# A change to a kernel

A Trainium2 kernel in raw Bass. Each change is traced through the code before it is run; then its result is given, and at the end why.

## The inputs

From the reference program:

~~~python
kernel_name = 'mk_xattn_ffn_d2_seqx_r4_a445f1'
~~~

The reference program's inputs, by name, type and shape:

~~~text
x: float32 [16, 128, 256]
ctx_1024: float32 [16, 128, 256]
mask_BxS2_if1: int32 [16, 128]
L0_xattn_igate_w: float32 [8, 768]
L0_xattn_igate_b: float32 [8]
L0_xattn_fgate_w: float32 [8, 768]
L0_xattn_fgate_b: float32 [8]
L0_xattn_ln_scale: float32 [256]
L0_ffn_w_gate: int32 [768, 256]
L0_ffn_w_up: int32 [768, 256]
L0_ffn_w_down: int32 [256, 768]
L1_xattn_W: float32 [256, 256]
L1_xattn_diagonal: float32 [256]
L1_ffn_w1_w: float32 [1024, 256]
L1_ffn_w1_s: float32 [1024]
L1_ffn_w2_w: float32 [1024, 256]
L1_ffn_w2_s: float32 [1024]
L1_ffn_h1_w: float32 [1024, 1024]
L1_ffn_h1_s: float32 [1024]
L1_ffn_h2_w: float32 [1024, 1024]
L1_ffn_h2_s: float32 [1024]
L1_ffn_w3_w: float32 [256, 1024]
L1_ffn_w3_s: float32 [256]
~~~

## The kernel

This version passes the check below. Parts that the changes do not touch are left out, as marked.

~~~python
from contextlib import ExitStack
import concourse.bass as bass
from concourse import mybir
from concourse.alu_op_type import AluOpType as ALU
ACT = mybir.ActivationFunctionType
F32 = mybir.dt.float32
F32R = mybir.dt.float32r
BF16 = mybir.dt.bfloat16
I32 = mybir.dt.int32
U16 = mybir.dt.uint16
AX = mybir.AxisListType
P = 128
NB, S, D = 16, 128, 256
NH, DH = 8, 32
KD = D // P
Q = 4
G = NB // Q
GT = Q * S
HB = 768
MB = HB // P
HD = 1024
MD = HD // P
VW = DH + 1
PVW = 3 * VW
UN = 2 * Q
RA = 3 + 3 * Q
MOVES = 16 * 6
MASKED = 1e30
BIG = 3e38
SCALE_B = 1.0 / 127.0
RS_DH = float(DH) ** -0.5
NEG = -10000.0
EXP_ONLY, EXP_AND_LN, SILU = 0, 6, 18
EPS = 1e-6
CONSTS = 16 * 10
NRAW = 2 * G
W_ALL = 2 * KD * HD + MD * D + 2 * MD * HD
# ... lines 38 to 41 left out
FLAG_BUFS = 4
FLAG_ITEMS = G * FLAG_BUFS
FLAG_W = W_ALL // FLAG_ITEMS
RING = 2
ITEMS_G = 3 * MD + 2
class Chain:
    def __init__(self, eng, sem, per, index):
        self.eng, self.sem, self.per, self.base, self.n = eng, sem, per, index * per, 0
    def step(self, ins):
        ins.then_inc(self.sem, 1)
        self.n += 1
    def settle(self):
        self.eng.wait_ge(self.sem, self.base + self.n)
    def settle_apart(self):
        self.settle()
        self.eng.sem_inc(self.sem, 1)
        self.n += 1
    def start_apart(self):
        self.eng.sem_inc(self.sem, 1)
        self.n += 1
    def end(self):
        assert self.n == self.per, (self.n, self.per)
def two_layers(nc, x_in, ctx_in, ctxT_in, mask_in, gw_in, gb_in, lns_in, l0gu_in, l0d_in, xaw_in, diag_in,
               w_all_in, s_cols_in, s3_in, ident_in, tri_in, ones_rows_in, out):
    es = ExitStack()
    base = [(nc.sbuf_base + 63) // 64 * 64]
    sizes = {F32: 4, F32R: 4, I32: 4, BF16: 2, U16: 2}
    def place(at, name, shape, dt):
        n = sizes[dt]
        for d in shape[1:]:
            n *= d
        t = nc.alloc_sbuf_tensor_at(name, shape, dt, offset=at[0])
        at[0] += (n + 31) // 32 * 32
        return t
    def sem(name):
        return es.enter_context(nc.semaphore(name))
    with es:
# ... lines 79 to 91 left out
        assert rawd_at[0] <= base[0]
        xT = place(base, "xT", [P, 2, 2, KD, GT], F32R)
        xn = place(base, "xn", [P, Q, D], F32)
        stage_at = [base[0]]
        stage = place(base, "stage", [P, 2, HD], F32)
        kstC = place([stage_at[0]], "kstC", [P, 2, KD, GT], F32)
        silD = place(stage_at, "silD", [P, 2, GT], F32)
        h32 = place(stage_at, "h32", [P, 2, GT], F32)
        xaw = place(base, "xaw", [P, 2, KD, D], F32R)
        idf = place(base, "idf", [P, P], F32)
        idb = place(base, "idb", [P, P], BF16)
        tri = place(base, "tri", [P, Q, S], BF16)
        lns = place(base, "lns", [P, D], F32)
        s3 = place(base, "s3", [P, D], F32)
        st6 = place(base, "st6", [P, Q, 6], F32)
        mv = place(base, "mv", [P, Q, 2], F32)
        ve = place(base, "ve", [P, Q], F32)
        rstd = place(base, "rstd", [P, Q], F32)
        mhalf = place(base, "mhalf", [P, Q], F32)
        h6 = place(base, "h6", [P, 6], F32)
        hmv = place(base, "hmv", [P, 2, 2], F32)
        hve = place(base, "hve", [P, 2], F32)
        hrs = place(base, "hrs", [P, 2], F32)
        hnm = place(base, "hnm", [P, 2], F32)
        hnb = place(base, "hnb", [P, 2], F32)
        mone = place(base, "mone", [P, 1], F32)
        scol = place(base, "scol", [P, 4, MD], F32)
        diag = place(base, "diag", [P, KD], F32)
        facc = place(base, "facc", [P, 2 * G + FLAG_ITEMS], F32)
        fsum = place(base, "fsum", [P, 2], F32)
        onec = place(base, "onec", [P, 1], F32)
# ... lines 123 to 134 left out
        V = place(r1, "V", [P, 2, Q, NH + 2, VW], F32)
# ... lines 136 to 158 left out
        a3 = [r2b[0]]
# ... lines 160 to 162 left out
        NR = NH * Q
        gi = place(a3, "gi", [NR, S], F32)
        gf = place(a3, "gf", [NR, S], F32)
        gb = place(a3, "gb", [NR, 2], F32)
        fab = place(a3, "fab", [NR, S], F32)
        fmn = place(a3, "fmn", [NR, S], F32)
        fl = place(a3, "fl", [NR, S], F32)
        one_r = place(a3, "one_r", [NR, S], F32)
        cs = place(a3, "cs", [NR, S], F32)
        Z = place(a3, "Z", [NR, 2, S], F32)
        zr = place(a3, "zr", [NR, 2, S], F32)
        zp = place(a3, "zp", [NR, 3, 2, S], BF16)
        Er = place(a3, "Er", [NR, S], F32)
        ET = place(a3, "ET", [P, 2, NR], F32)
        hm = place(a3, "hm", [P, 2, NH, DH], F32)
        graw = place(a3, "graw", [P, 3 * KD, 2 * NH], F32)
        gsum = place(a3, "gsum", [P, KD, 2 * NH], F32)
        assert a3[0] <= nc.sbuf_usable_end, a3[0]
        b3 = [r2b[0]]
        hB = place(b3, "hB", [P, 2, MB, GT], F32R)
        silB = place(b3, "silB", [P, 2, GT], F32)
        hfB = place(b3, "hfB", [P, 2, GT], F32)
        assert b3[0] <= nc.sbuf_usable_end, b3[0]
        ps = es.enter_context(nc.psum_tensor("ps", [P, 8, GT], F32))
        TR, EX, QK, PV = 0, 2, 4, 6
        GB, UB, OB = 2, 4, 6
        PJ, SCB, ATB = 2, 4, 5
# ... lines 190 to 204 left out
        def tr_bank(c):
            return ps[:, TR + c, :]
        def move_rows(sp, u):
            for part in range(3):
                sp.dma_start(Rr[part:part + 1, u, :, :, :, :], zp[:, part, 0, :]).then_inc(s["z_moved"], 16)
                sp.dma_start(Lr[3 + part * Q:3 + part * Q + Q, u, :, :, :], zp[:, part, 1, :])\
                    .then_inc(s["z_moved"], 16)
        block = es.enter_context(nc.Block())
        @block.sync
        def _(sp):
            sp.dma_start(x[:, 0:Q, :], x_in[0:Q].rearrange("b s d -> s b d")).then_inc(s["x_first"], 16)
            sp.dma_start(idf[:, :], ident_in).then_inc(s["ident_ld"], 16)
            sp.dma_start(kstA[:, :, :], ctxT_in[:, :, 0:GT]).then_inc(ctxT_ld[0], 16)
            sp.dma_start(graw[:, :, :], gw_in).then_inc(s["gw_ld"], 16)
            sp.dma_start(x[:, Q:2 * Q, :], x_in[Q:2 * Q].rearrange("b s d -> s b d")).then_inc(s["x_second"], 16)
# ... lines 220 to 228 left out
            sp.wait_ge(s["klo_done"], 1)
            sp.dma_start(kstA[:, :, :], ctxT_in[:, :, GT:2 * GT]).then_inc(ctxT_ld[1], 16)
            sp.wait_ge(s["const_set"], 3)
            def values(g, u):
                for q in range(Q):
                    sp.dma_start(V[:, u, q, 0:NH, 0:DH],
                                 ctx_in[Q * g + q].rearrange("t (h d) -> t h d", d=DH)).then_inc(v_ld[u], 16)
            def queries_in(g, u, q):
                if q == 0:
                    sp.wait_ge(s["xlo_done"], KD * (g + 1))
                    sp.wait_ge(s["xhi_done"], KD * (g + 1))
                sp.wait_ge(s["qk_done"], UN * g + 2 * q + 2)
                for j in range(Q):
                    sp.dma_start(Qb[DH * j:DH * j + DH, q % 2, :, :, j, :].bitcast(F32),
                                 xT[DH * j:DH * j + DH, u, :, :, q * S:(q + 1) * S].bitcast(F32))\
                        .then_inc(qb_ld[q % 2], 16)
            def gates_in(g):
                sp.wait_ge(s["gate_copied"], g + 1)
                sp.dma_start(gi[:, :], gsb[0:NH, :].rearrange("h (q t) -> h q t", q=Q)).then_inc(s["gate_moved"], 16)
                sp.dma_start(gf[:, :], gsb[NH:2 * NH, :].rearrange("h (q t) -> h q t", q=Q))\
                    .then_inc(s["gate_moved"], 16)
            def lead_in(g, u):
                values(g, u)
                queries_in(g, u, 0)
                sp.wait_ge(s["z_ready"], g + 1)
                move_rows(sp, u)
                queries_in(g, u, 1)
# ... lines 256 to 275 left out
                    if u == 0:
                        lead_in(gn, 1 - u)
                    else:
                        with sp.If(i < 1):
                            lead_in(gn, 1 - u)
            for u in range(2):
                sp.dma_start(kstC[:, u, :, :], ctxT_in[:, :, u * GT:(u + 1) * GT]).then_inc(ctxT_ld[u], 16)
            sp.wait_ge(s["flag_sums"], 1)
            sp.wait_ge(s["pv_done"], NB + 2)
            with sp.Fori(0, G) as g:
                for m in range(FLAG_BUFS):
                    sp.wait_ge(s["flag_used"], FLAG_BUFS * g + m + 1)
                    sp.dma_start(looked[:, m, :], w_all_in[:, bass.ds((FLAG_BUFS * g + m) * FLAG_W, FLAG_W)])\
                        .then_inc(flag_ld[m], 16)
            with sp.Fori(0, 2) as i:
                for u in range(2):
# ... lines 292 to 294 left out
                    for q in range(Q):
                        sp.dma_start(V[:, u, q, 0:NH, 0:DH],
                                     ctx_in[Q * g + q].rearrange("t (h d) -> t h d", d=DH))\
                            .then_inc(v_ld[u], 16)
# ... lines 299 to 311 left out
                    def block_in(dst, src):
                        nonlocal n
                        if n < RING:
                            sp.wait_ge(s["d_out"], Q * g + 1)
                        else:
                            sp.wait_ge(s["d_pre"], 3 * MD * g + n - RING + 1)
                        sp.dma_start(dst, src).then_inc(ring_ld[n % RING], 16)
                        n += 1
# ... lines 320 to 330 left out
        def _(pool):
            own = [0]
            def step(ins):
                ins.then_inc(s["pool_own"], 1)
                own[0] += 1
            def settle():
                pool.wait_ge(s["pool_own"], own[0])
            pool.sem_inc(s["xA_done"], 2)
            step(nc.gpsimd.memset(mhalf[:, :], -0.5))
            step(nc.gpsimd.memset(mone[:, :], -1.0))
            step(nc.gpsimd.memset(gw[:, :, :, :].bitcast(F32), 0.0))
            nc.gpsimd.memset(Qb[:, 0, :, :, :, :].bitcast(F32), 0.0).then_inc(s["const_set"], 1)
            pool.wait_ge(s["gw_ld"], 16)
            step(nc.gpsimd.tensor_tensor(gsum[:, :, :], graw[:, KD:2 * KD, :], graw[:, 2 * KD:3 * KD, :], ALU.add))
            settle()
            W = 2 * NH
            step(nc.gpsimd.tensor_copy(gw[:, 0, 0:KD, 0:W], graw[:, 0:KD, :]))
            step(nc.gpsimd.tensor_copy(gw[:, 0, KD:2 * KD, 0:W], gsum[:, :, :]))
            settle()
            nc.gpsimd.tensor_tensor(gw[:, 1, 0:KD, 0:W], graw[:, 0:KD, :], gw[:, 0, 0:KD, 0:W], ALU.subtract)\
# ... lines 351 to 353 left out
            def inv_root(n):
                pool.wait_ge(s["mv_ready"], n + 1)
                nc.gpsimd.tensor_tensor(rstd[:, :], ve[:, :], mhalf[:, :], ALU.pow).then_inc(s["rstd_ready"], 1)
            def k_lo(n, kst, u):
                pool.wait_ge(s["khi_done"], n + 1)
                nc.gpsimd.tensor_tensor(kT[:, u, 1, :, :], kst, kT[:, u, 0, :, :], ALU.subtract)\
                    .then_inc(s["klo_done"], 1)
# ... lines 361 to 365 left out
            def pieces(i, u):
                gu = (slice(None), bass.ds(i, 1), u)
                pool.dma_start(l0[:, 0, bass.ds(i, 1), u, :], l0gu_in[gu]).then_inc(s["hi_ld"], 16)
                pool.dma_start(rawgu[:, bass.ds(i, 1), u, :], l0gu_in[gu]).then_inc(s["hi_ld"], 16)
                if u == 0:
                    pool.dma_start(xaw[:, 0, bass.ds(i, 1), :], xaw_in[:, bass.ds(i, 1), :]).then_inc(s["hi_ld"], 16)
                    pool.dma_start(rawx[:, bass.ds(i, 1), :], xaw_in[:, bass.ds(i, 1), :]).then_inc(s["hi_ld"], 16)
                else:
                    m = bass.ds(i * (MB // 2), MB // 2)
                    pool.dma_start(l0d[:, 0, m, :], l0d_in[:, m, :]).then_inc(s["hi_ld"], 16)
                    pool.dma_start(rawd[:, bass.ds(i, 1), :, :].rearrange("p a m w -> p (a m) w"), l0d_in[:, m, :])\
                        .then_inc(s["hi_ld"], 16)
            pieces(0, 0)
            def lows(i, u):
                nc.gpsimd.tensor_tensor(l0[:, 1, bass.ds(i, 1), u, :], rawgu[:, bass.ds(i, 1), u, :],
                                        l0[:, 0, bass.ds(i, 1), u, :], ALU.subtract).then_inc(s["l0_lo"], 1)
                if u == 0:
                    nc.gpsimd.tensor_tensor(xaw[:, 1, bass.ds(i, 1), :], rawx[:, bass.ds(i, 1), :],
                                            xaw[:, 0, bass.ds(i, 1), :], ALU.subtract).then_inc(s["l0_lo"], 1)
                else:
                    m = bass.ds(i * (MB // 2), MB // 2)
                    nc.gpsimd.tensor_tensor(l0d[:, 1, m, :], rawd[:, bass.ds(i, 1), :, :],
                                            l0d[:, 0, m, :], ALU.subtract).then_inc(s["l0_lo"], 1)
            def h_root(b, par):
                pool.wait_ge(s["hstat_ready"], b + 1)
                c = slice(par, par + 1)
                nc.gpsimd.tensor_tensor(hnm[:, c], hmv[:, par, 0:1], mone[:, :], ALU.mult).then_inc(s["root_own"], 1)
                nc.gpsimd.tensor_tensor(hrs[:, c], hve[:, c], mhalf[:, 0:1], ALU.pow).then_inc(s["root_own"], 1)
                pool.wait_ge(s["root_own"], 2 * b + 2)
                nc.gpsimd.tensor_tensor(hnb[:, c], hnm[:, c], hrs[:, c], ALU.mult).then_inc(s["hrs_ready"], 1)
            def h_add(b, par):
                h = hm[:, par, :, :].rearrange("p h d -> p (h d)")
                pool.wait_ge(s["hn_done"], b + 1)
                nc.gpsimd.tensor_tensor(h, h, lns[:, :], ALU.mult).then_inc(s["scaled"], 1)
                pool.wait_ge(s["scaled"], b + 1)
                pool.sem_inc(s["pool_x"], 1)
                nc.gpsimd.tensor_tensor(x[:, b, :], x[:, b, :], h, ALU.add).then_inc(s["xA_done"], 1)
            with pool.Fori(0, 2) as i:
                for u in range(2):
                    g = 2 * i + u
                    gn = g + 1 if u == 0 else G // 2
                    b0 = Q * g
                    if u == 0:
                        with pool.If(i > 0):
                            h_root(2 * Q - 1, 1)
                            k_lo(G - 1, kstA[:, :, :], 1)
                            h_add(2 * Q - 2, 0)
                    else:
                        h_root(b0 - 1, 1)
                        with pool.If(i < 1):
                            k_lo(2, kstA[:, :, :], 0)
                        h_add(b0 - 2, 0)
                    h_root(b0, 0)
                    if u == 0:
                        inv_root(g + 2)
                        with pool.If(i > 0):
                            h_add(2 * Q - 1, 1)
                    else:
                        with pool.If(i < 1):
                            inv_root(3)
                        h_add(b0 - 1, 1)
                    pool.wait_ge(s["hi_ld"], 64 * (g + 1))
                    lows(i, u)
                    h_root(b0 + 1, 1)
                    h_add(b0, 0)
                    if u == 0:
                        pieces(i, 1)
                    else:
                        with pool.If(i < 1):
                            pieces(1, 0)
                    h_root(b0 + 2, 0)
                    h_add(b0 + 1, 1)
            h_root(NB - 1, 1)
            h_add(NB - 2, 0)
            h_add(NB - 1, 1)
            inv_root(G + 1)
            pool.wait_ge(s["xA_done"], NB + 2)
            for u in range(2):
                k_lo(G + u, kstC[:, u, :, :], u)
            for k in range(MD):
                pool.dma_start(h1[:, k, :], w_all_in[:, SEC_H1 + k * HD:SEC_H1 + (k + 1) * HD])\
                    .then_inc(s["h1_ld"], 16)
            with pool.Fori(0, G) as g:
                inv_root(g + G + 2)
            pool.wait_ge(s["flag_sums"], 2)
            pool.dma_start(w1[:, :, :], w_all_in[:, SEC_W1:SEC_W2].rearrange("p (k f) -> p k f", k=KD))\
                .then_inc(s["w_ld"], 16)
            pool.dma_start(w2[:, :, :], w_all_in[:, SEC_W2:SEC_W3].rearrange("p (k f) -> p k f", k=KD))\
                .then_inc(s["w_ld"], 16)
            pool.dma_start(w3[:, :, :], w_all_in[:, SEC_W3:SEC_H1].rearrange("p (k f) -> p k f", k=MD))\
                .then_inc(s["w_ld"], 16)
# ... lines 457 to 471 left out
            with pool.Fori(0, 2) as i:
                for u in range(2):
# ... lines 474 to 480 left out
                    for q in range(Q):
                        pool.wait_ge(s["xD_done"], 2 + Q * g + q + 1)
                        pool.dma_start(out[Q * g + q], x[:, Q * g + q, :]).then_inc(s["out_done"], 16)
            pool.wait_ge(s["out_done"], 16 * NB)
        @block.tensor
        def _(pe):
# ... lines 487 to 491 left out
            def turn_x(n, first=False):
                pe.wait_ge(s["xn_ready"], n + 1)
                if not first:
                    pe.wait_ge(s["xlo_done"], KD * n)
                for c in range(KD):
                    for q in range(Q):
                        last = nc.tensor.transpose(ps[:, TR + c, q * S:(q + 1) * S], xn[:, q, c * P:(c + 1) * P],
                                                   idf[:, :])
                last.then_inc(s["tr_done"], 1)
            def three(o, lhs, rhs, first, last, weight_moves=False):
                mm(o, lhs(0), rhs(0), start=first, stop=False)
                mm(o, lhs(0), rhs(1), start=False, stop=False)
                return mm(o, lhs(1), rhs(0), start=False, stop=last)
            def two(o, lhs, rhs, first, last, weight_moves=False):
                mm(o, lhs(0), rhs(0), start=first, stop=False)
                if weight_moves:
                    return mm(o, lhs(1), rhs(0), start=False, stop=last)
                return mm(o, lhs(0), rhs(1), start=False, stop=last)
            def gates(g, u):
                pe.wait_ge(s["klo_done"], g + 1)
                pe.wait_ge(s["xlo_done"], KD * (g + 1))
                for c in range(2 * KD):
                    src = (lambda p, c=c: xT[:, u, p, c, :]) if c < KD else (lambda p, c=c: kT[:, u, p, c - KD, :])
                    last = three(tr_bank(0), lambda p, c=c: gw[:, p, c, :], src, c == 0, c == 2 * KD - 1)
                last.then_inc(s["gate_done"], 1)
            def turn_e(g):
                pe.wait_ge(s["er_ready"], g + 1)
                pe.sem_inc(s["pe_own"], 1)
                nc.tensor.transpose(ps[:, TR + 1, 0:NR], Er[:, :], idf[0:NR, 0:NR]).then_inc(s["er_turned"], 1)
            def expo(g, u, k):
                q, quad = k // 2, k % 2
                n = UN * g + k
                if k == 0:
                    pe.wait_ge(s["z_moved"], MOVES * (g + 1))
                pe.wait_ge(s["d_ready"], n + 1)
                mm(ps[:, EX + quad, :], Lr[:, u, quad, q, :], Rr[:, u, :, quad, q, :],
                   start=True, stop=False)
                mm(ps[:, EX + quad, :], idb[:, :], tri[:, :, :], start=False, stop=True)\
                    .then_inc(s["expo_done"], 1)
            def qk(g, u, k):
                q, quad = k // 2, k % 2
                n = UN * g + k
                if quad == 0:
                    pe.wait_ge(qb_ld[q % 2], 64 * (2 * g + q // 2 + 1))
                pe.wait_ge(s["c_ready"], n + 1)
                three(ps[:, QK + quad, :], lambda p: kT[:, u, p, quad, q * S:(q + 1) * S],
                      lambda p: Qb[:, q % 2, p, quad, :, :], True, True).then_inc(s["qk_done"], 1)
            def pv(b, par, nth, q):
                if q == 0:
                    pe.wait_ge(v_ld[par], 16 * Q * nth)
                pe.wait_ge(s["pv_used"], b + 1)
                for quad in range(2):
                    pe.wait_ge(s["c_ready"], 2 * b + quad + 3)
                    for j in range(Q):
                        h = Q * quad + j
                        last = mm(ps[:, PV + quad, j * PVW:(j + 1) * PVW], Cts[q % 2][:, quad, j, :],
                                  V[:, par, q, h:h + 3, :], start=True, stop=True)
                last.then_inc(s["pv_done"], 1)
# ... lines 550 to 579 left out
                    def ahead():
                        pe.wait_ge(s["gate_copied"], gn + 1)
                        pe.wait_ge(s["et_ready"], gn + 1)
                        turn_x(g + 2 if u == 0 else 3)
# ... lines 584 to 590 left out
            pv(NB - 1, 1, 2, Q - 1)
            pe.wait_ge(s["pv_used"], NB + 1)
            pe.wait_ge(s["l0_lo"], NRAW)
            pe.wait_ge(s["flag_ready"], 1)
# ... lines 595 to 612 left out
                        def down(q, ks):
                            for k in ks:
                                if q == 0:
                                    pe.wait_ge(s["hlo_ready"], MB * g + k + 3)
                                last = by(ps[:, OB + q % 2, 0:D], lambda p: hB[:, p, k, q * S:(q + 1) * S],
                                          lambda p: l0d[:, p, k, :], k == 0, k == MB - 1, weight_moves=True)
                            if k == MB - 1:
                                last.then_inc(s["down_done"], 1)
# ... lines 621 to 631 left out
            with pe.Else():
                stage_b(False)
            pe.wait_ge(s["xB_done"], NB + 2)
            def keys(g, u):
                pe.wait_ge(s["klo_done"], G + g + 1)
                for m in range(KD):
                    pe.wait_ge(s["qrc_done"], KD * g + m + 1)
                    for c in range(KD):
                        last = three(ps[:, PJ + m, :], lambda p: xaw[:, p, c, m * P:(m + 1) * P],
                                     lambda p: kT[:, u, p, c, :], c == 0, c == KD - 1)
                    last.then_inc(s["kr_done"], 1)
            def queries(g, u):
                pe.wait_ge(s["xlo_done"], KD * (2 * G + g + 1))
                for m in range(KD):
                    pe.wait_ge(s["krc_done"], KD * g + m + 1)
                    for c in range(KD):
                        last = three(ps[:, PJ + m, :], lambda p: xaw[:, p, c, m * P:(m + 1) * P],
                                     lambda p: xT[:, u, p, c, :], c == 0, c == KD - 1)
                    last.then_inc(s["qr_done"], 1)
# ... lines 651 to 655 left out
            with pe.Fori(0, 2) as i:
                for u in range(2):
# ... lines 658 to 678 left out
                    for q in range(Q):
                        mm(ps[:, OB + q // 2, (q % 2) * D:(q % 2 + 1) * D].rearrange("p (h d) -> p h d", d=DH),
                           alT[:, q, :], V[:, u, q, 0:NH, 0:DH], start=True, stop=True).then_inc(s["av_done"], 1)
            pe.wait_ge(s["xC_done"], NB + 2)
            pe.wait_ge(s["w_ld"], 48)
            pe.wait_ge(s["h1_ld"], 16 * MD)
            pe.wait_ge(s["h2_ld"], 16 * MD)
            def wide(o, lhs, rhs, k, n_k, general):
                for p in range(2):
                    a, b = lhs(k, p), rhs(k, p)
                    if general:
                        a, b = a.bitcast(F32), b.bitcast(F32)
                    last = mm(o, a, b, start=(k == 0 and p == 0), stop=(k == n_k - 1 and p == 1))
                return last
# ... lines 693 to 699 left out
                        def block_wait():
                            if general:
                                pe.wait_ge(ring_ld[item % RING], 16 * ((ITEMS_G // RING) * g + item // RING + 1))
                        def block_free(last, name):
                            nonlocal item
                            last.then_inc(s[name], 1)
                            item += 1
# ... lines 707 to 767 left out
        def _(act):
# ... lines 769 to 773 left out
            def x_hi(n, par):
                for c in range(KD):
                    act.wait_ge(s["tr_done"], n + 1)
                    fn(xT[:, par, 0, c, :], tr_bank(c), ACT.Copy).then_inc(s["xhi_done"], 1)
            def k_hi(nth, kst, par):
                act.wait_ge(ctxT_ld[par], 16 * nth)
                fn(kT[:, par, 0, :, :], kst, ACT.Copy).then_inc(s["khi_done"], 1)
            def gate_copy(g):
                act.wait_ge(s["gate_done"], g + 1)
                fn(gsb[:, :], ps[0:2 * NH, TR, :], ACT.Copy).then_inc(s["gate_copied"], 1)
            def log_part(g):
                act.wait_ge(s["ab_ready"], g + 1)
                fn(fl[:, :], fab[:, :], ACT.Exp, scale=-1.0).then_inc(s["act_own"], 1)
                act.wait_ge(s["act_own"], g + 1)
                fn(fl[:, :], fl[:, :], ACT.Ln, bias=1.0).then_inc(s["ln_ready"], 1)
            def floor_part(g):
                act.wait_ge(s["ncs_ready"], g + 1)
                fn(Er[:, :], Er[:, :], ACT.Exp).then_inc(s["er_ready"], 1)
            def low_sum(view, to, name):
                low = view.bitcast(U16).rearrange("p (w a) -> p w a", a=2)[:, :, 0:1]
                fn(view.rearrange("p (w a) -> p w a", a=1), low, ACT.Copy, accum_out=to).then_inc(s[name], 1)
            def table_set(n):
                nc.scalar.add_instruction(mybir.InstLoadActFuncSet(name=nc.get_next_instruction_name(),
                                                                   engine=mybir.EngineType.Activation,
                                                                   act_func_set_id=n))
            def h_scale(b, par):
                h = hm[:, par, :, :].rearrange("p h d -> p (h d)")
                act.wait_ge(s["hrs_ready"], b + 1)
                fn(h, h, ACT.Identity, bias=hnb[:, par:par + 1], scale=hrs[:, par:par + 1]).then_inc(s["hn_done"], 1)
            table_set(EXP_AND_LN)
            k_hi(1, kstA[:, :, :], 0)
# ... lines 805 to 810 left out
            with act.Fori(0, 2) as i:
                for u in range(2):
# ... lines 813 to 815 left out
                    for k in range(UN):
# ... lines 817 to 820 left out
                        fn(Dt[:, quad, :, :], ps[:, EX + quad, :].rearrange("p (j t) -> p j t", j=Q), ACT.Exp,
                           scale=-1.0).then_inc(s["d_ready"], 1)
                        if k == 0:
                            if u == 0:
                                with act.If(i > 0):
                                    k_hi(2, kstA[:, :, :], 1)
                                    h_scale(2 * Q - 2, 0)
                            else:
                                h_scale(Q * g - 2, 0)
                                more(lambda: k_hi(2, kstA[:, :, :], 0))
                        if k == 2:
                            if u == 0:
                                with act.If(i > 0):
                                    h_scale(2 * Q - 1, 1)
                            else:
                                h_scale(Q * g - 1, 1)
                        if k in (4, 6):
                            h_scale(Q * g + k // 2 - 2, k // 2 % 2)
                        if k == 1:
                            more(lambda: gate_copy(gn))
                        if k == 3:
                            more(lambda: log_part(gn))
                        if k == 4:
                            more(lambda: floor_part(gn))
# ... lines 845 to 851 left out
                            if u == 0:
                                x_hi(g + 2, u)
                            else:
                                more(lambda: x_hi(3, u))
            act.wait_ge(s["raw_seen"], G + G // 2)
            fn(facc[:, 0:2 * G], facc[:, 0:2 * G], ACT.Copy, accum_out=fsum[:, 0:1]).then_inc(s["flag_sums"], 1)
            h_scale(NB - 2, 0)
            act.wait_ge(s["qk_done"], UN * G + 4)
            for u in range(2):
                k_hi(3, kstC[:, u, :, :], u)
            h_scale(NB - 1, 1)
            table_set(SILU)
            act.wait_ge(s["xA_done"], NB + 2)
            def look(g, m):
                act.wait_ge(flag_ld[m], 16 * (g + 1))
                low_sum(looked[:, m, :], facc[:, bass.ds(FLAG_BUFS * g + m + 2 * G, 1)], "flag_used")
            with act.Fori(0, 2) as i:
                for u in range(2):
                    g = 2 * i + u
# ... lines 871 to 882 left out
                            look(g, m // 2)
                    x_hi(G + g + 1, 1 - u)
                    look(g, 2)
                    look(g, 3)
            act.wait_ge(s["flag_used"], FLAG_ITEMS + FLAG_BUFS)
            fn(facc[:, 2 * G:], facc[:, 2 * G:], ACT.Copy, accum_out=fsum[:, 1:2]).then_inc(s["flag_sums"], 1)
            def relu_keys(g):
                for m in range(KD):
                    act.wait_ge(s["kr_done"], KD * g + m + 1)
                    fn(kr[:, m, :], ps[:, PJ + m, :], ACT.Relu).then_inc(s["krc_done"], 1)
            table_set(EXP_ONLY)
            act.wait_ge(s["down_done"], NB)
            relu_keys(0)
            with act.Fori(0, 2) as i:
# ... lines 897 to 908 left out
            table_set(SILU)
            act.wait_ge(s["av_done"], NB + 2 * Q)
            with act.Fori(0, 2) as i:
                for u in range(2):
# ... lines 913 to 938 left out
        def _(dve):
# ... lines 940 to 952 left out
            dve.sem_inc(s["d_lo"], 2)
            def x_stats(n, b0):
                ch = Chain(dve, s["dve_prep"], 2 * Q + 1, n)
                for q in range(Q):
                    ch.step(v.bn_stats(st6[:, q, :], x[:, b0 + q, :]))
                ch.settle_apart()
                for q in range(Q):
                    ch.step(v.bn_aggr(mv[:, q, :], st6[:, q, :]))
                ch.settle()
                ch.end()
                v.tensor_scalar(ve[:, :], mv[:, :, 1], 1e-5, None, ALU.add).then_inc(s["mv_ready"], 1)
            def x_norm(n, b0):
                dve.wait_ge(s["rstd_ready"], n + 1)
                for q in range(Q):
                    last = v.tensor_scalar(xn[:, q, :], x[:, b0 + q, :], mv[:, q, 0:1], rstd[:, q:q + 1],
                                           ALU.subtract, ALU.mult)
                last.then_inc(s["xn_ready"], 1)
            def x_lo(n, par):
                for c in range(KD):
                    dve.wait_ge(s["xhi_done"], KD * n + c + 1)
                    v.tensor_tensor(xT[:, par, 1, c, :], tr_bank(c), xT[:, par, 0, c, :], ALU.subtract)\
                        .then_inc(s["xlo_done"], 1)
            A2 = 9
            def gate_a(g):
                dve.wait_ge(s["gate_moved"], 32 * (g + 1))
                ch = Chain(dve, s["dve_a2"], A2, g)
                ch.step(v.tensor_scalar(fmn[:, :], gf[:, :], gb[:, 1:2], None, ALU.add))
                ch.settle()
                v.scalar_tensor_tensor(out=fab[:, :], in0=fmn[:, :], scalar=-1.0, in1=fmn[:, :], op0=ALU.mult,
                                       op1=ALU.max).then_inc(s["ab_ready"], 1)
                return ch
            def gate_b(g, ch):
                dve.wait_ge(s["ln_ready"], g + 1)
                ch.settle()
                ch.step(v.scalar_tensor_tensor(out=fl[:, :], in0=fmn[:, :], scalar=0.0, in1=fl[:, :],
                                               op0=ALU.min, op1=ALU.subtract))
                ch.settle()
                ch.step(v.tensor_tensor_scan(cs[:, :], one_r[:, :], fl[:, :], 0.0, ALU.mult, ALU.add))
                ch.settle()
                ch.step(v.scalar_tensor_tensor(out=Z[:, 1, :], in0=gi[:, :], scalar=gb[:, 0:1], in1=cs[:, :],
                                               op0=ALU.add, op1=ALU.subtract))
                ch.settle()
                ch.step(v.tensor_scalar(Z[:, 1, :], Z[:, 1, :], -1.0, None, ALU.mult))
                ch.settle()
                ch.step(v.tensor_tensor_scan(Z[:, 0, :], Z[:, 1, :], Z[:, 1, :], BIG, ALU.min, ALU.min))
                ch.settle()
                v.tensor_tensor(Er[:, :], Z[:, 0, :], cs[:, :], ALU.subtract).then_inc(s["ncs_ready"], 1)
            def gate_c(g, ch):
                ch.step(v.tensor_copy(zp[:, 0, :, :], Z[:, :, :]))
                ch.settle()
                ch.step(v.tensor_tensor(zr[:, :, :], Z[:, :, :], zp[:, 0, :, :], ALU.subtract))
                ch.settle()
                ch.step(v.tensor_copy(zp[:, 1, :, :], zr[:, :, :]))
                ch.settle()
                v.tensor_tensor(zp[:, 2, :, :], zr[:, :, :], zp[:, 1, :, :], ALU.subtract).then_inc(s["z_ready"], 1)
                ch.end()
            def floor_copy(g, par):
                dve.wait_ge(s["er_turned"], g + 1)
                v.tensor_scalar(ET[:, par, :], ps[:, TR + 1, 0:NR], EPS, None, ALU.add).then_inc(s["et_ready"], 1)
            def weigh(g, k):
                n, q, quad = UN * g + k, k // 2, k % 2
                dve.wait_ge(s["d_ready"], n + 3)
                dve.wait_ge(s["qk_done"], n + 5)
                dve.wait_ge(s["pv_done"], Q * g + q + 1)
                v.scalar_tensor_tensor(out=Cts[q % 2][:, quad, :, :].rearrange("p j t -> p (j t)"),
                                       in0=ps[:, QK + quad, :], scalar=RS_DH,
                                       in1=Dt[:, quad, :, :].rearrange("p j t -> p (j t)"),
                                       op0=ALU.mult, op1=ALU.mult).then_inc(s["c_ready"], 1)
            def finish(b, par, q):
                ch = Chain(dve, s["dve_unit"], 7, b)
                pvb = ps[:, PV:PV + 2, 0:Q * PVW].rearrange("p a (j w) -> p a j w", j=Q)
                floor = ET[:, par, :].rearrange("p (j a q) -> p a j q", a=2, q=Q)[:, :, :, q]
                flat = hm[:, q % 2, :, :].rearrange("p h d -> p (h d)")
                dve.wait_ge(s["pv_done"], b + 3)
                ch.step(v.tensor_scalar(den[:, 0, :, :], pvb[:, :, :, DH], -1.0, EPS, ALU.mult, ALU.add))
                ch.step(v.scalar_tensor_tensor(out=den[:, 1, :, :], in0=pvb[:, :, :, DH], scalar=EPS, in1=floor,
                                               op0=ALU.add, op1=ALU.max))
                ch.settle()
                ch.step(v.tensor_tensor(den[:, 1, :, :], den[:, 0, :, :], den[:, 1, :, :], ALU.max))
                ch.settle()
                ch.step(v.reciprocal(den[:, 2, :, :], den[:, 1, :, :]))
                ch.settle()
                dve.wait_ge(s["xA_done"], b + 1)
                v.tensor_tensor(hm[:, q % 2, :, :].rearrange("p (a j) d -> p a j d", a=2), pvb[:, :, :, 0:DH],
                                den[:, 2, :, :].rearrange("p a (j o) -> p a j o", o=1).to_broadcast([P, 2, Q, DH]),
                                ALU.mult).then_inc(s["pv_used"], 1)
                dve.wait_ge(s["pv_used"], b + 2)
                ch.step(v.bn_stats(h6[:, :], flat))
                ch.settle_apart()
                ch.step(v.bn_aggr(hmv[:, q % 2, :], h6[:, :]))
                ch.settle()
                v.tensor_scalar(hve[:, q % 2:q % 2 + 1], hmv[:, q % 2, 1:2], 1e-5, None, ALU.add)\
                    .then_inc(s["hstat_ready"], 1)
                ch.end()
            v.memset(one_r[:, :], 1.0)
            v.memset(onec[:, :], 1.0)
            v.memset(facc[:, :], 0.0)
            v.memset(Qb[:, 1, :, :, :, :].bitcast(F32), 0.0).then_inc(s["const_set"], 1)
# ... lines 1051 to 1067 left out
            with dve.Fori(0, 2) as i:
                for u in range(2):
# ... lines 1070 to 1075 left out
                    for q in range(Q):
# ... lines 1077 to 1080 left out
                            def close():
                                finish(last, 1 - u, Q - 1)
                            before(close)
                        if q == 1:
                            more(lambda: state.update(ch=gate_a(gn)))
                            finish(b - 1, u, q - 1)
                            more(lambda: gate_b(gn, state["ch"]))
                            if u == 0:
                                dve.wait_ge(s["xA_done"], 2 * g + 2)
                                x_stats(g + 2, 8 - 8 * i)
                            else:
                                more(lambda: x_stats(3, 3 * Q))
                        if q == 2:
                            more(lambda: gate_c(gn, state["ch"]))
                            finish(b - 1, u, q - 1)
# ... lines 1096 to 1103 left out
                                x_lo(g + 2, u)
                            else:
                                more(lambda: x_lo(3, u))
            dve.wait_ge(s["flag_tot"], 1)
            v.tensor_scalar(fint[:, 0:1], ps[0:1, EX, 0:1], 0.0, None, ALU.is_gt).then_inc(s["flag_ready"], 1)
            finish(NB - 1, 1, Q - 1)
            dve.wait_ge(s["xA_done"], NB + 2)
            with dve.Fori(0, 2) as i:
                for u in range(2):
                    g = 2 * i + u
                    gn = g + 1 if u == 0 else G // 2
                    b1 = Q * (g + 1) if u == 0 else 8 - 8 * i
                    dve.wait_ge(s["xB_done"], Q * g + 2)
# ... lines 1117 to 1132 left out
                    for q in range(Q):
                        dve.wait_ge(s["down_done"], Q * g + q + 1)
                        b = Q * g + q
                        v.scalar_tensor_tensor(out=x[:, b, :], in0=ps[:, OB + q % 2, 0:D], scalar=SCALE_B,
                                               in1=x[:, b, :], op0=ALU.mult, op1=ALU.add).then_inc(s["xB_done"], 1)
            dve.wait_ge(s["xB_done"], NB + 2)
            x_stats(2 * G + 1, Q)
            x_norm(2 * G + 1, Q)
            def scale_queries(g):
                for m in range(KD):
                    dve.wait_ge(s["qr_done"], KD * g + m + 1)
                    v.tensor_scalar(qr[:, m, :], ps[:, PJ + m, :], 0.0, diag[:, m:m + 1], ALU.max, ALU.mult)\
                        .then_inc(s["qrc_done"], 1)
            dve.wait_ge(s["flag_tot"], 2)
            v.tensor_scalar(fint[:, 1:2], ps[0:1, OB, 0:1], 0.0, None, ALU.is_gt).then_inc(s["flag_ready"], 1)
            scale_queries(0)
            with dve.Fori(0, 2) as i:
                for u in range(2):
# ... lines 1151 to 1153 left out
                    dve.wait_ge(s["mask_ld"], 16 * (g + 1))
                    v.tensor_scalar(mf[:, :, :], mk[:, :, :], -NEG, NEG, ALU.mult, ALU.add).then_inc(s["mask_free"], 1)
                    dve.wait_ge(s["sc_done"], g + 1)
                    dve.wait_ge(s["mask_free"], g + 2)
# ... lines 1158 to 1162 left out
                    ch.settle()
                    v.tensor_scalar(nmx[:, :], smx[:, :], -1.0, None, ALU.mult).then_inc(s["sm_ready"], 1)
                    x_lo(2 * G + g + 1, 1 - u)
                    if u == 0:
# ... lines 1167 to 1180 left out
                    for q in range(Q):
# ... lines 1182 to 1184 left out
                        v.scalar_tensor_tensor(out=x[:, b, :], in0=ps[:, OB + q // 2, (q % 2) * D:(q % 2 + 1) * D],
                                               scalar=rrs[:, q:q + 1],
                                               in1=x[:, b, :], op0=ALU.mult, op1=ALU.add).then_inc(s["xC_done"], 1)
            dve.wait_ge(s["av_done"], NB + 2 * Q)
            dve.wait_ge(s["xC_done"], NB + 2)
            with dve.Fori(0, 2) as i:
                for u in range(2):
# ... lines 1192 to 1223 left out
                    for q in range(Q):
# ... lines 1225 to 1229 left out
                        dve.wait_ge(s["ot_ready"], b + 1)
                        v.tensor_tensor(x[:, b, :], x[:, b, :], ot[:, q % 2, :], ALU.add).then_inc(s["xD_done"], 1)
def if_later(eng, i, f):
    with eng.If(i > 0):
        f()
def if_more(eng, i, f):
    with eng.If(i < 1):
        f()
def kernel(x, ctx_1024, mask_BxS2_if1, L0_xattn_igate_w, L0_xattn_igate_b, L0_xattn_fgate_w, L0_xattn_fgate_b,
# ... lines 1239 to 1244 left out
    def rows(w):
        t = np.asarray(w).T
        return np.ascontiguousarray(t.reshape(t.shape[0] // P, P, t.shape[1]).transpose(1, 0, 2))
    def cols(v):
        return np.asarray(v).reshape(-1, P).T
# ... lines 1250 to 1288 left out
    args = {k: nc.dram_tensor(k, a.shape, mybir.dt.from_np(a.dtype), kind="ExternalInput").ap()
            for k, a in arrays.items()}
    args["out"] = nc.dram_tensor("out", (NB, S, D), F32, kind="ExternalOutput").ap()
# ... lines 1292 to 1295 left out
~~~

## The check

Each version is built for the chip and then run in the instruction-level simulator with its race detector on. The run must end, and the outputs must be finite and agree with the reference within bounds. A version can fail by a data race, a semaphore race, a deadlock, NaN or inf, wrong values, a read of memory that it has not written, or a refusal by the build. The simulator fills memory that was never written with NaN and refuses most reads of bytes that still belong to an earlier tile. The race detector takes semaphore waits and drains, with what follows from them, as order. Queue order serves between TensorE's matmuls and transposes, except in the row-tile case below; on another engine it does not order a compute instruction's write after an earlier compute instruction's read, whatever the distance. It also counts as data races, when nothing orders them, two engines on one PSUM bank and 32-partition quadrant, reads included; two matmuls from different row tiles of one tiling mode into one bank and quadrant; and two Pool instructions in which different Q7 cores both read or both write the same 16 partitions, the cores being counted from each operand's start partition. A wait on an engine's compute instruction covers its earlier compute instructions. Most reads of SBUF or PSUM bytes last written under another tensor's name are refused, padding included.

## Change 1, to the kernel above

~~~diff
--- before.py
+++ after.py
@@ -95,6 +95,7 @@
         stage_at = [base[0]]
         stage = place(base, "stage", [P, 2, HD], F32)
         kstC = place([stage_at[0]], "kstC", [P, 2, KD, GT], F32)
+        hm = place([stage_at[0] + KD * GT * 4], "hm", [P, Q, NH, DH], F32)
         silD = place(stage_at, "silD", [P, 2, GT], F32)
         h32 = place(stage_at, "h32", [P, 2, GT], F32)
         xaw = place(base, "xaw", [P, 2, KD, D], F32R)
@@ -109,11 +110,11 @@
         rstd = place(base, "rstd", [P, Q], F32)
         mhalf = place(base, "mhalf", [P, Q], F32)
         h6 = place(base, "h6", [P, 6], F32)
-        hmv = place(base, "hmv", [P, 2, 2], F32)
-        hve = place(base, "hve", [P, 2], F32)
-        hrs = place(base, "hrs", [P, 2], F32)
-        hnm = place(base, "hnm", [P, 2], F32)
-        hnb = place(base, "hnb", [P, 2], F32)
+        hmv = place(base, "hmv", [P, Q, 2], F32)
+        hve = place(base, "hve", [P, Q], F32)
+        hrs = place(base, "hrs", [P, Q], F32)
+        hnm = place(base, "hnm", [P, Q], F32)
+        hnb = place(base, "hnb", [P, Q], F32)
         mone = place(base, "mone", [P, 1], F32)
         scol = place(base, "scol", [P, 4, MD], F32)
         diag = place(base, "diag", [P, KD], F32)
@@ -174,7 +175,6 @@
         zp = place(a3, "zp", [NR, 3, 2, S], BF16)
         Er = place(a3, "Er", [NR, S], F32)
         ET = place(a3, "ET", [P, 2, NR], F32)
-        hm = place(a3, "hm", [P, 2, NH, DH], F32)
         graw = place(a3, "graw", [P, 3 * KD, 2 * NH], F32)
         gsum = place(a3, "gsum", [P, KD, 2 * NH], F32)
         assert a3[0] <= nc.sbuf_usable_end, a3[0]
@@ -279,6 +279,8 @@
                         with sp.If(i < 1):
                             lead_in(gn, 1 - u)
             for u in range(2):
+                if u == 1:
+                    sp.wait_ge(s["xA_done"], NB + 4)
                 sp.dma_start(kstC[:, u, :, :], ctxT_in[:, :, u * GT:(u + 1) * GT]).then_inc(ctxT_ld[u], 16)
             sp.wait_ge(s["flag_sums"], 1)
             sp.wait_ge(s["pv_done"], NB + 2)
@@ -335,7 +337,7 @@
                 own[0] += 1
             def settle():
                 pool.wait_ge(s["pool_own"], own[0])
-            pool.sem_inc(s["xA_done"], 2)
+            pool.sem_inc(s["xA_done"], 4)
             step(nc.gpsimd.memset(mhalf[:, :], -0.5))
             step(nc.gpsimd.memset(mone[:, :], -1.0))
             step(nc.gpsimd.memset(gw[:, :, :, :].bitcast(F32), 0.0))
@@ -407,39 +409,39 @@
                     b0 = Q * g
                     if u == 0:
                         with pool.If(i > 0):
-                            h_root(2 * Q - 1, 1)
                             k_lo(G - 1, kstA[:, :, :], 1)
-                            h_add(2 * Q - 2, 0)
+                            h_root(2 * Q - 1, 3)
+                            h_add(2 * Q - 2, 2)
                     else:
-                        h_root(b0 - 1, 1)
                         with pool.If(i < 1):
                             k_lo(2, kstA[:, :, :], 0)
-                        h_add(b0 - 2, 0)
+                        h_root(b0 - 1, 3)
+                        h_add(b0 - 2, 2)
                     h_root(b0, 0)
                     if u == 0:
                         inv_root(g + 2)
                         with pool.If(i > 0):
-                            h_add(2 * Q - 1, 1)
+                            h_add(2 * Q - 1, 3)
                     else:
                         with pool.If(i < 1):
                             inv_root(3)
-                        h_add(b0 - 1, 1)
+                        h_add(b0 - 1, 3)
+                    h_root(b0 + 1, 1)
                     pool.wait_ge(s["hi_ld"], 64 * (g + 1))
                     lows(i, u)
-                    h_root(b0 + 1, 1)
                     h_add(b0, 0)
+                    h_root(b0 + 2, 2)
                     if u == 0:
                         pieces(i, 1)
                     else:
                         with pool.If(i < 1):
                             pieces(1, 0)
-                    h_root(b0 + 2, 0)
                     h_add(b0 + 1, 1)
-            h_root(NB - 1, 1)
-            h_add(NB - 2, 0)
-            h_add(NB - 1, 1)
+            h_root(NB - 1, 3)
+            h_add(NB - 2, 2)
+            h_add(NB - 1, 3)
             inv_root(G + 1)
-            pool.wait_ge(s["xA_done"], NB + 2)
+            pool.wait_ge(s["xA_done"], NB + 4)
             for u in range(2):
                 k_lo(G + u, kstC[:, u, :, :], u)
             for k in range(MD):
@@ -824,18 +826,18 @@
                             if u == 0:
                                 with act.If(i > 0):
                                     k_hi(2, kstA[:, :, :], 1)
-                                    h_scale(2 * Q - 2, 0)
+                                    h_scale(2 * Q - 2, 2)
                             else:
-                                h_scale(Q * g - 2, 0)
+                                h_scale(Q * g - 2, 2)
                                 more(lambda: k_hi(2, kstA[:, :, :], 0))
                         if k == 2:
                             if u == 0:
                                 with act.If(i > 0):
-                                    h_scale(2 * Q - 1, 1)
+                                    h_scale(2 * Q - 1, 3)
                             else:
-                                h_scale(Q * g - 1, 1)
+                                h_scale(Q * g - 1, 3)
                         if k in (4, 6):
-                            h_scale(Q * g + k // 2 - 2, k // 2 % 2)
+                            h_scale(Q * g + k // 2 - 2, k // 2 - 2)
                         if k == 1:
                             more(lambda: gate_copy(gn))
                         if k == 3:
@@ -855,13 +857,13 @@
                                 more(lambda: x_hi(3, u))
             act.wait_ge(s["raw_seen"], G + G // 2)
             fn(facc[:, 0:2 * G], facc[:, 0:2 * G], ACT.Copy, accum_out=fsum[:, 0:1]).then_inc(s["flag_sums"], 1)
-            h_scale(NB - 2, 0)
+            h_scale(NB - 2, 2)
             act.wait_ge(s["qk_done"], UN * G + 4)
             for u in range(2):
                 k_hi(3, kstC[:, u, :, :], u)
-            h_scale(NB - 1, 1)
+            h_scale(NB - 1, 3)
             table_set(SILU)
-            act.wait_ge(s["xA_done"], NB + 2)
+            act.wait_ge(s["xA_done"], NB + 4)
             def look(g, m):
                 act.wait_ge(flag_ld[m], 16 * (g + 1))
                 low_sum(looked[:, m, :], facc[:, bass.ds(FLAG_BUFS * g + m + 2 * G, 1)], "flag_used")
@@ -1022,7 +1024,7 @@
                 ch = Chain(dve, s["dve_unit"], 7, b)
                 pvb = ps[:, PV:PV + 2, 0:Q * PVW].rearrange("p a (j w) -> p a j w", j=Q)
                 floor = ET[:, par, :].rearrange("p (j a q) -> p a j q", a=2, q=Q)[:, :, :, q]
-                flat = hm[:, q % 2, :, :].rearrange("p h d -> p (h d)")
+                flat = hm[:, q, :, :].rearrange("p h d -> p (h d)")
                 dve.wait_ge(s["pv_done"], b + 3)
                 ch.step(v.tensor_scalar(den[:, 0, :, :], pvb[:, :, :, DH], -1.0, EPS, ALU.mult, ALU.add))
                 ch.step(v.scalar_tensor_tensor(out=den[:, 1, :, :], in0=pvb[:, :, :, DH], scalar=EPS, in1=floor,
@@ -1033,15 +1035,15 @@
                 ch.step(v.reciprocal(den[:, 2, :, :], den[:, 1, :, :]))
                 ch.settle()
                 dve.wait_ge(s["xA_done"], b + 1)
-                v.tensor_tensor(hm[:, q % 2, :, :].rearrange("p (a j) d -> p a j d", a=2), pvb[:, :, :, 0:DH],
+                v.tensor_tensor(hm[:, q, :, :].rearrange("p (a j) d -> p a j d", a=2), pvb[:, :, :, 0:DH],
                                 den[:, 2, :, :].rearrange("p a (j o) -> p a j o", o=1).to_broadcast([P, 2, Q, DH]),
                                 ALU.mult).then_inc(s["pv_used"], 1)
                 dve.wait_ge(s["pv_used"], b + 2)
                 ch.step(v.bn_stats(h6[:, :], flat))
                 ch.settle_apart()
-                ch.step(v.bn_aggr(hmv[:, q % 2, :], h6[:, :]))
-                ch.settle()
-                v.tensor_scalar(hve[:, q % 2:q % 2 + 1], hmv[:, q % 2, 1:2], 1e-5, None, ALU.add)\
+                ch.step(v.bn_aggr(hmv[:, q, :], h6[:, :]))
+                ch.settle()
+                v.tensor_scalar(hve[:, q:q + 1], hmv[:, q, 1:2], 1e-5, None, ALU.add)\
                     .then_inc(s["hstat_ready"], 1)
                 ch.end()
             v.memset(one_r[:, :], 1.0)
@@ -1086,7 +1088,7 @@
                             finish(b - 1, u, q - 1)
                             more(lambda: gate_b(gn, state["ch"]))
                             if u == 0:
-                                dve.wait_ge(s["xA_done"], 2 * g + 2)
+                                dve.wait_ge(s["xA_done"], 2 * g + 4)
                                 x_stats(g + 2, 8 - 8 * i)
                             else:
                                 more(lambda: x_stats(3, 3 * Q))
@@ -1107,7 +1109,7 @@
             dve.wait_ge(s["flag_tot"], 1)
             v.tensor_scalar(fint[:, 0:1], ps[0:1, EX, 0:1], 0.0, None, ALU.is_gt).then_inc(s["flag_ready"], 1)
             finish(NB - 1, 1, Q - 1)
-            dve.wait_ge(s["xA_done"], NB + 2)
+            dve.wait_ge(s["xA_done"], NB + 4)
             with dve.Fori(0, 2) as i:
                 for u in range(2):
                     g = 2 * i + u
~~~

### Trace

1. Hunks in order.
- `hm` placed at `stage_at[0] + KD * GT * 4`, now `[P, Q, NH, DH]`, four slots.
- `hmv`, `hve`, `hrs`, `hnm`, `hnb` go from 2 to 4 slots.
- The old `hm` leaves the `a3` region.
- SP: before the `kstC` load for u = 1, a new `sp.wait_ge(s["xA_done"], NB + 4)`.
- Pool: the `xA_done` credit goes from 2 to 4.
- Pool loop: slots follow b mod 4; `k_lo` moves ahead of `h_root(.., 3)`, `h_root(b0 + 1, 1)` ahead of `lows`, `h_root(b0 + 2, 2)` ahead of `pieces`; tail wait becomes NB + 4.
- ACT: slots 2, 3 and `k // 2 - 2`; tail slots; wait NB + 4.
- DVE: `finish` uses slot `q`; `xA_done` waits become `2 * g + 4` and `NB + 4`.

2. Bytes of the new `hm`. `stage` is 2 × 1024 × 4 = 8192 bytes per partition. `kstC` is 2 × 2 × 512 × 4 = 8192 from the same start. The offset is 2 × 512 × 4 = 4096, and `hm` takes 4 × 256 × 4 = 4096, so `hm` is exactly the bytes of `kstC[:, 1]` and of `h32`. `kstC[:, 0]` at bytes 0 to 4095 is disjoint from it. Uses of `h32` fall in lines left out. Growth elsewhere is a few tens of bytes, with 2048 freed in `a3`.

3. Does the credit of 4 guard the four slots? `finish(b)` waits `dve.wait_ge(s["xA_done"], b + 1)`. With 4 credited, b + 1 means b − 3 adds, so `h_add(b - 4)` is done. For b = 0 to 3 the wait is met at once and slots 0 to 3 are fresh. For b = 4 the value 5 needs `h_add(0)`, the last reader of slot 0. For b = 15 the value 16 needs 12 adds, so `h_add(11)`, slot 3. That closes `hm`. `h_add(b-4)` follows `hn_done`, hence the `h_scale` that read `hrs` and `hnb`, and the `h_root` before it that read `hmv` and `hve`; the same wait covers those slots.

4. Are the slot names consistent across engines? DVE uses q. Pool's b0, b0 + 1, b0 + 2 use 0, 1, 2, and the carried-over blocks 3 and 2 match b0 − 1 and b0 − 2. ACT at k = 4 calls b = 4g with slot 0, at k = 6 b = 4g + 1 with slot 1, at k = 0 of the next group b = 4g − 2 with slot 2, at k = 2 slot 3. The tail calls 14 with 2 and 15 with 3. All agree. `root_own` waits `2 * b + 2` still hold because the `h_root` calls still ascend in b.

5. Does the new Pool order stop anything in the loop? For u = 1 with i = 0, `k_lo(2, ..)` waits `khi_done` 3, from ACT's `k_hi(2, .., 0)` at k = 0 after `h_scale(Q * g - 2, 2)` for b = 2. That one needs `hrs_ready` 3, from `h_root(2, 2)` in the previous trip, ahead of `k_lo`. For u = 0 with i = 1, ACT issues `k_hi` before `h_scale(6, 2)`. No cycle in the printed lines. `x_stats` at g = 2 waits 2 × 2 + 4 = 8, four adds, the same as 6 under the credit of 2.

6. The new SP wait: who supplies NB + 4 = 20? The printed increments of `xA_done` are the credit of 4 and one per `h_add`. Twenty therefore needs all 16 adds, the last being `h_add(NB - 1, 3)`. Pool's tail is `h_root(15, 3)`, `h_add(14, 2)`, `h_add(15, 3)`. Inside `h_add(15, 3)` stands `pool.wait_ge(s["hn_done"], b + 1)`, value 16.

7. Who gives `hn_done` its sixteenth count? Only `h_scale` increments it. By the printed calls: g = 0 supplies b = 0, 1; u = 1 of i = 0 supplies 2, 3, 4, 5; g = 2 supplies 6, 7, 8, 9; g = 3 supplies 10 to 13; the tail supplies 14 and 15. So the sixteenth is `h_scale(NB - 1, 3)` in ACT's tail.

8. What precedes it on ACT? The order is `h_scale(NB - 2, 2)`, the wait `qk_done` ≥ UN·G + 4 = 36, then `for u in range(2): k_hi(3, kstC[:, u, :, :], u)`, and only then `h_scale(NB - 1, 3)`. `k_hi` begins with `act.wait_ge(ctxT_ld[par], 16 * nth)`: for u = 1, `ctxT_ld[1]` ≥ 48.

9. Can `ctxT_ld[1]` reach 48 without the delayed load? The first 16 come from the prelude load of `ctxT_in[:, :, GT:2 * GT]`. The loop's loads are left out, but `k_hi(2, kstA[:, :, :], 1)` requires 32, the second load, for group 3. Four context groups alternate over two parities, so each parity has two loads, and `kstC[:, u]` is the third: 16 × 3 = 48. That load is the one SP now holds back.

10. The cycle is thus: SP waits for 20 on `xA_done` before issuing the `kstC[:, 1]` load; the twentieth comes from Pool's `h_add(15, 3)`; that waits for `hn_done` 16; ACT issues `h_scale(15, 3)` only after `k_hi` for u = 1, which waits for the held load. The Trainium skill's PSUM page states that ScalarE's queue is strict FIFO, so `h_scale(15, 3)` cannot pass the blocked `k_hi`. No branch or spare credit intervenes.

11. What was the order before? Without that SP wait, `kstC[:, 1]` loaded independently of the last `h_add`, so ACT's `k_hi` before `h_scale(15)` was harmless. The wait is needed for the new overlap of `hm` and `kstC[:, 1]`, but ACT's sequence was left unchanged around it.

12. Remaining places. DVE's `wait_ge(s["xA_done"], NB + 4)`, Pool's own tail wait and ACT's later wait count correctly, yet all sit behind the same missing add. Whether a left-out line reads `stage` while `hm` is live stays open; the printed lines show no such access.

13. Weighing. Slots, credit and loop order close. The cycle of steps 6 to 10 is independent of timing and is met at the end of the first stage, before any later use of `h32`. The forecast is a run that stops with SP, ACT and Pool waiting on one another.

Verdict before the run: it deadlocks (chance of passing: 3 in 100).

### Result

The version deadlocked.

~~~text
DeadlockException: Deadlock detected!
simulate(): machine quiescent with 25 timeline(s) still parked — deadlock:
  core 0 I-2160: parked on SemWait { wait: SyncWait { sync_type: semaphore, id: 147, ant_name: Some("silu_ready"), wait_mode: sem_ge_reg, wait_value: None, wait_reg: Some("PE_tmp_2157") }, receive_overhead_ns: 29 }
  core 0 I-336: parked on SemWait { wait: SyncWait { sync_type: semaphore, id: 152, ant_name: Some("xA_done"), wait_mode: sem_ge_imm, wait_value: Some(20), wait_reg: None }, receive_overhead_ns: 0 }
  core 0 I-5303: parked on SemWait { wait: SyncWait { sync_type: semaphore, id: 201, ant_name: Some("ctxT_ld1"), wait_mode: sem_ge_imm, wait_value: Some(48), wait_reg: None }, receive_overhead_ns: 8 }
[cut]
~~~

## Trying a fix

Step 10 found this cycle. In the message, I-336 parks on `xA_done` at 20, its new wait, and I-5303 on `ctxT_ld1` at 48, its `k_hi`. PE's `silu_ready` likely waits downstream; the list is cut. The repair must issue `h_scale(NB - 1, 3)` before that `k_hi`.

~~~diff
--- before.py
+++ after.py
@@ -860,7 +860,7 @@
             h_scale(NB - 2, 2)
             act.wait_ge(s["qk_done"], UN * G + 4)
+            h_scale(NB - 1, 3)
             for u in range(2):
                 k_hi(3, kstC[:, u, :, :], u)
-            h_scale(NB - 1, 3)
             table_set(SILU)
             act.wait_ge(s["xA_done"], NB + 4)
~~~

`h_scale(NB - 1, 3)` needs only `finish(15)` and `h_root(15, 3)`; no printed line there needs the third `k_hi` calls. Then `h_add(15, 3)` brings `xA_done` to 20 and the load follows every use of `hm`. Counts and space stay. A left-out use of `stage` or an `xA_done` wait still on the credit of 2 could surface; the printed lines suggest neither, so a pass is likely. Chance of passing: 88 in 100.

The patched version passed the check.

The run confirms that the one move breaks the cycle; `hm`, its four slots and SP's guard stay. It was not run on a chip. Given up: both `k_hi` calls now follow `h_scale(NB - 1, 3)`, though only u = 1 had to. "I-336 parks on `xA_done` at 20, its new wait" is likely SP's, but DVE waits for 20 too. The remark on PE's `silu_ready` rests on left-out lines.

## Why change 1 failed

The deciding rule is that ScalarE's queue is strict FIFO, from the Trainium skill's PSUM page; the cycle itself is from the code. The same ACT order stands in the passing original: there `hm` lay elsewhere, and SP loaded `kstC[:, 1]` without waiting for the last `h_add`.

A chip would hang too: the Trainium skill's page on debugging hangs lists unsatisfiable semaphore waits as a cause.

The trace in hindsight. The forecast was right, and by the real cause: steps 6 to 10, with step 8's ACT order deciding.

One side remark is false. Step 2: "Growth elsewhere is a few tens of bytes". `place` rounds to 32: `hmv` goes from 16 to 32 bytes, the other four from 8 to 16, and every one still takes 32, so growth is zero.

Step 9 leaned on left-out loop loads for its count of 48; the printed `16 * nth` with nth = 3 gives the wait value, and the message shows it unmet. Step 12's doubt about unseen `stage` accesses is not settled by the deadlock itself; the patched version, with the same `hm` placement, passed the check.

To carry over. When a load gets a new wait, as here for the readers of a buffer overlaid on its destination, follow that count back through each engine's queue. Check that no increment that the wait needs sits behind a wait for the same load.
